# A change to a kernel

A Trainium2 kernel in Tile. Each change is traced through the code before it is run; then its result is given, and at the end why.

## The inputs

From the reference program:

~~~python
kernel_name = 'mk_macaron_d1_jaxref_r4_72aa84'
_drawn_inputs = setup_inputs
def setup_inputs(seed: int=0):
    np.random.seed(seed)
    _w = jnp.asarray
    def _L0_attn_setup():
        import jax, jax.numpy as jnp
        import numpy as np
        B, S, D = (2, 512, 512)
        N_HEADS, N_KV_HEADS = (16, 4)
        HEAD_DIM = D // N_HEADS
        def _apply_rope(xh, positions):
            Dh = xh.shape[-1]
            half = Dh // 2
            freqs = 1.0 / 10000.0 ** (jnp.arange(half, dtype=jnp.float32) / half)
            angles = positions[:, None].astype(jnp.float32) * freqs[None, :]
            cos, sin = (jnp.cos(angles), jnp.sin(angles))
            xp = xh.reshape(*xh.shape[:-1], half, 2)
            x0, x1 = (xp[..., 0], xp[..., 1])
            r0 = x0 * cos - x1 * sin
            r1 = x0 * sin + x1 * cos
            return jnp.stack([r0, r1], axis=-1).reshape(xh.shape)
        key = jax.random.key(seed)
        ks = jax.random.split(key, 5)
        x = jax.random.normal(ks[0], (B, S, D), dtype=jnp.float32)
        W_q = jax.random.normal(ks[1], (D, D), dtype=jnp.float32) * 0.02
        W_k = jax.random.normal(ks[2], (D, N_KV_HEADS * HEAD_DIM), dtype=jnp.float32) * 0.02
        W_v = jax.random.normal(ks[3], (D, N_KV_HEADS * HEAD_DIM), dtype=jnp.float32) * 0.02
        W_o = jax.random.normal(ks[4], (D, D), dtype=jnp.float32) * 0.02
        return {'x': x, 'W_q': W_q, 'W_k': W_k, 'W_v': W_v, 'W_o': W_o}
    _L0_attn_in = _L0_attn_setup()
    def _L0_ffn_setup():
        import jax, jax.numpy as jnp
        import numpy as np
        def _sparsify_2to4(h):
            B, S, I = h.shape
            g = h.reshape(B, S, I // 4, 4)
            a = jnp.abs(g)
            _, idx = jax.lax.top_k(a, 2)
            pos = jnp.arange(4)
            mask = (pos == idx[..., 0:1]) | (pos == idx[..., 1:2])
            return (g * mask.astype(g.dtype)).reshape(B, S, I)
        key = jax.random.key(seed)
        k1, k2, k3, k4 = jax.random.split(key, 4)
        B, S, H, I = (4, 512, 512, 2048)
        x = jax.random.normal(k1, (B, S, H), dtype=jnp.float32)
        w_gate = jax.random.normal(k2, (H, I), dtype=jnp.float32) / np.sqrt(H)
        w_up = jax.random.normal(k3, (H, I), dtype=jnp.float32) / np.sqrt(H)
        w_down = jax.random.normal(k4, (I, H), dtype=jnp.float32) / np.sqrt(I)
        return {'x': x, 'w_gate': w_gate, 'w_up': w_up, 'w_down': w_down}
    _L0_ffn_in = _L0_ffn_setup()
    _d = {'L0_attn_x': _L0_attn_in['x'], 'L0_attn_W_q': _L0_attn_in['W_q'], 'L0_attn_W_k': _L0_attn_in['W_k'], 'L0_attn_W_v': _L0_attn_in['W_v'], 'L0_attn_W_o': _L0_attn_in['W_o'], 'L0_ffn_w_gate': _L0_ffn_in['w_gate'], 'L0_ffn_w_up': _L0_ffn_in['w_up'], 'L0_ffn_w_down': _L0_ffn_in['w_down']}
    _x0 = _d['L0_attn_x']
    _d['L0_attn_x'] = jax.random.normal(jax.random.fold_in(jax.random.key(seed), 1), (8, 512, 512), dtype=_x0.dtype)
    del _x0
    return _d
def setup_inputs(seed=0):
    import zlib
    import numpy as np
    out = dict(_drawn_inputs(seed))
    spreads = {}
    factors = {'L0_attn_W_q': 8.0, 'L0_attn_W_k': 8.0, 'L0_attn_W_v': 5.002, 'L0_attn_W_o': 5.093}
    for name, (base, spread) in spreads.items():
        noise = np.random.default_rng([zlib.crc32(name.encode()), seed]).standard_normal(out[name].shape)
        drawn = base * np.exp(spread * noise) if base else spread * noise
        out[name] = jnp.asarray(drawn.astype(out[name].dtype))
    for name, factor in factors.items():
        out[name] = (out[name] * factor).astype(out[name].dtype)
    return out
~~~

## The kernel

This version passes the check below. Parts that the changes do not touch are left out, as marked.

~~~python
import math
from collections import deque
from contextlib import ExitStack
from functools import partial
import concourse.bass as bass
import concourse.tile as tile
from concourse import mybir
from concourse._compat import with_exitstack
from concourse.masks import make_identity
FP = mybir.dt.float32
BF = mybir.dt.bfloat16
AF = mybir.ActivationFunctionType
ALU = mybir.AluOpType
AX = mybir.AxisListType
PSUM = bass.MemoryType.PSUM
P = 128
N_HEADS, N_KV, HD = 16, 4, 32
EPS = 1e-5
SWAP = [i ^ 1 for i in range(32)]
# ... lines 20 to 32 left out
):
    nc = tc.nc
    B, S, D = x.shape
    ND = D // P
    NT = S // P
    NCH = w_gu.shape[0]
    KV = N_KV * HD
    HALF = S // 2
# ... lines 41 to 43 left out
    xtp = ctx.enter_context(tc.tile_pool(name="xtp", bufs=2))
# ... lines 45 to 48 left out
    cp = ctx.enter_context(tc.tile_pool(name="cp", bufs=2))
# ... lines 50 to 52 left out
    qkvp = ctx.enter_context(tc.tile_pool(name="qkvp", bufs=1))
    pp = ctx.enter_context(tc.tile_pool(name="pp", bufs=2))
    xnp = ctx.enter_context(tc.tile_pool(name="xnp", bufs=4))
# ... lines 56 to 58 left out
    ps_sc = ctx.enter_context(tc.tile_pool(name="ps_sc", bufs=1, space=PSUM))
    ps_acc = ctx.enter_context(tc.tile_pool(name="ps_acc", bufs=1, space=PSUM))
    ctx.enter_context(tc.manual_schedule())
    tokens = []
    for b in range(B):
        between = [dram.tile([S, D], FP, name=f"x{i}_{b}") for i in (1, 2)]
        tokens.append([x[b], *between, out[b]])
    def load_x(b, i):
        xb = xp.tile([P, NT, D], FP, tag="x", name="x")
        for t in range(NT):
            nc.sync.dma_start(out=xb[:, t, :], in_=tokens[b][i][t * P : (t + 1) * P, :])
        return xb
    Q11, Q12, Q22, Q21 = range(4)
    gu_sums = [dram.tile([P, 4, 2, ND // 2, P], FP, name=f"gu_{i}") for i in range(2 * NCH)]
    def load_gu(i, made):
        w = wgp.tile([P, 4, 2, ND // 2, P], FP, tag="w", name="w")
        t = wgp.tile([P, 4, 2, ND // 2, P], FP, tag="t", name="t")
        if made:
# ... lines 77 to 83 left out
    gu = {(0, 0, 0): load_gu(0, False)}
    ident = const.tile([P, P], FP, name="ident")
    make_identity(nc, ident)
    minus_half = const.tile([P, 1], FP, name="minus_half")
    nc.vector.memset(minus_half, -0.5)
    ones = const.tile([P, P], BF, name="ones")
    nc.vector.memset(ones, 1.0)
    ones32 = const.tile([P, HD], FP, name="ones32")
    nc.vector.memset(ones32, 1.0)
    dummy = const.tile([P, 2], FP, name="dummy")
    nc.vector.memset(dummy, 0.0)
# ... lines 95 to 120 stand in the diff
        def tile(self, shape, dtype, name):
            ensure(self.uses.popleft())
            self.uses.append([])
            return self.pool.tile(shape, dtype, tag=self.tag, name=name)
        def used(self, entry, back=0):
            self.uses[-1 - back].append(entry)
            return entry
    p_slots = Slots(pp, "p", 2)
    w_slots = Slots(work, "w", 2)
    row_slots = Slots(cp, "row", 2)
    corner_slots = Slots(cp, "corner", 2)
    wa_slots = Slots(wap, "wa", 1)
    sc_slots = Slots(ps_sc, "sc", 1)
    acc_slots = Slots(ps_acc, "acc", 1)
    banks = deque([i, [], 0.0] for i in range(3))
# ... lines 136 to 164 stand in the diff
        for t in range(NT):
            xn.append(xnp.tile([P, D], FP, tag=tag, name="xn"))
            if xb is None:
                nc.sync.dma_start(out=xn[t], in_=src[t * P : (t + 1) * P, :])
        mv = small.tile([P, NT, 2], FP, tag="mv", name="mv")
        rs = small.tile([P, 4, NT], FP, tag="rs", name="rs")
        def moments(t):
            st = small.tile([P, 6], FP, tag="st", name="st")
            nc.vector.bn_stats(out=st, in_=xn[t] if xb is None else xb[:, t, :])
            nc.vector.bn_aggr(out=mv[:, t, :], in_=st)
        def scales(ts):
            at = slice(ts[0], ts[-1] + 1)
            va, r0, q, nb = (rs[:, i, at] for i in range(4))
            nc.gpsimd.tensor_scalar(va, mv[:, at, 1], EPS, None, ALU.add)
            nc.gpsimd.tensor_tensor(r0, va, minus_half.to_broadcast([P, len(ts)]), ALU.pow)
            for _ in range(2):
                nc.gpsimd.tensor_tensor(q, r0, r0, ALU.mult)
                nc.gpsimd.tensor_tensor(q, q, va, ALU.mult)
                nc.gpsimd.tensor_scalar(q, q, -0.5, 1.5, ALU.mult, ALU.add)
                nc.gpsimd.tensor_tensor(r0, r0, q, ALU.mult)
            nc.gpsimd.tensor_tensor(nb, mv[:, at, 0], r0, ALU.mult)
# ... lines 186 to 221 stand in the diff
            function(AF.Sqrt)
            for t in range(NT + 1):
                if t < NT:
                    moments(t)
                    va = rs[:, 0, t : t + 1]
                    nc.vector.tensor_scalar(va, mv[:, t, 1:2], EPS, None, ALU.add)
                    nc.scalar.activation(va, va, AF.Sqrt)
                if t:
                    i = t - 1
                    nc.vector.reciprocal(rs[:, 1, i : i + 1], rs[:, 0, i : i + 1])
                    nc.vector.tensor_scalar(
                        xn[i], xb[:, i, :], mv[:, i, 0:1], rs[:, 1, i : i + 1], ALU.subtract, ALU.mult
                    )
# ... lines 235 to 289 stand in the diff
                if half == 0:
                    nc.gpsimd.tensor_tensor(sums[:, 2], h11, h12, ALU.add)
                else:
                    nc.gpsimd.tensor_tensor(sums[:, 1], h21, h22, ALU.add)
                    nc.gpsimd.tensor_tensor(sums[:, 0], h11, h22, ALU.add)
                    nc.gpsimd.tensor_tensor(h12, h12, h22, ALU.subtract)
                    nc.gpsimd.tensor_tensor(h21, h21, h11, ALU.subtract)
            thin["halves"] = half + 1
    def step():
        us, ready = thin["next"]
        thin["next"] = next(thin["steps"], None)
        takes("dve", us, ready)
    def need(halves):
        while thin["halves"] < halves and thin["next"]:
            step()
    def begin(steps):
        while thin["next"]:
            step()
        thin["steps"] = steps
        thin["next"] = next(steps)
# ... lines 310 to 312 left out
    PRODUCTS = (
# ... lines 314 to 317 left out
        ("11+22", "11+22", ((0, 0, 1), (1, 1, 1))),
        ("12-22", "21+22", ((0, 0, 1),)),
        ("21-11", "11+12", ((1, 1, 1),)),
    )
    SUMS = ("11+22", "12-22", "21-11", "11+12", "21+22")
    combined = {
        (g, name): dram.tile([P, 4, HD2], FP, name=f"wd_{g}_{i}")
        for g in range(NCH // 2)
        for i, name in enumerate(SUMS)
    }
    def combine_down():
# ... lines 329 to 336 stand in the diff
                op = ALU.add if name[2] == "+" else ALU.subtract
# ... lines 338 to 346 stand in the diff
        if (g, name) in combined:
            nc.sync.dma_start(out=w, in_=combined[g, name])
        else:
            i = int(name[0]) - 1
            for q in range(2):
                nc.sync.dma_start(
                    out=w[:, 2 * q : 2 * q + 2, :], in_=w_down[2 * g + q][:, i::2, i * HD2 : (i + 1) * HD2]
                )
        return w
    def ffn(b, final, last):
        xT = normed[b, final]["xT"]
        done = tokens[b][3 if final else 1]
        def store(xb, ts):
            for t in ts:
                nc.sync.dma_start(out=done[t * P : (t + 1) * P, :], in_=xb[:, t, :])
        def products(hs, g):
            operands = []
            def load():
                if len(operands) < len(PRODUCTS):
                    operands.append(down_weights(g, PRODUCTS[len(operands)][1]))
            def product(i):
                name, _, quarters = PRODUCTS[i]
                y = Bank([P, 2, HD2], "y")
                for t in range(2):
                    for n in range(4):
                        h, e = hs[n // 2]
                        if name in ("11+22", "21+22", "11+12"):
                            part = e[:, ("11+22", "21+22", "11+12").index(name), n % 2, :]
                        else:
                            row, col = int(name[0]) - 1, int(name[1]) - 1
                            part = h[:, 2 * (n % 2) + col, row * HALF : (row + 1) * HALF]
                        nc.tensor.matmul(
                            out=y.tile[:, t, :],
                            lhsT=part[:, t * P : (t + 1) * P],
                            rhs=operands[i][:, n, :],
# ... lines 382 to 388 stand in the diff
                    to = xb[:, 2 * half : 2 * half + 2, side * HD2 : (side + 1) * HD2]
                    nc.vector.scalar_tensor_tensor(to, y.tile, 0.5 * sign, to, ALU.mult, ALU.add)
# ... lines 391 to 397 stand in the diff
            return [(1 if i < 2 else 2, partial(product, i)) for i in range(len(PRODUCTS))]
        def down(h, w, c, t):
            xb = xs[b, final]
            y = Bank([P, D], "y")
            for r in range(4):
# ... lines 403 to 412 stand in the diff
            n = cols.stop - cols.start
            for m in range(2):
                ps = Bank([P, n], "gu")
                for k in range(ND):
                    q = ((Q11, Q12), (Q21, Q22))[r % 2][k // 2]
# ... lines 418 to 437 stand in the diff
                            out=bank.tile[:, m, :],
                            lhsT=lhs[:, m, k, :],
                            rhs=rhs[:, k, :],
                            start=(first and m == 0 and k == 0),
# ... lines 442 to 452 stand in the diff
            x = Bank([P, 2, HALF], "x")
# ... lines 454 to 460 stand in the diff
            yield 0.5
            product(x, sums[:, 1], ts[:, 1], False, end)
            end = at_right = copied(right, x.tile)
            yield 0.5
            product(v, sums[:, 3], b22, False, at_corner)
            v.free(end=add(right, v, at_right))
            yield 0.5
# ... lines 468 to 476 stand in the diff
            at_left = add(left, z, 0.0)
            z.free(end=at_left)
# ... lines 479 to 491 stand in the diff
                nc.vector.tensor_tensor(t[:, j], a, b, op)
# ... lines 493 to 499 stand in the diff
                    (2, w[:, Q11], w[:, Q21], ALU.subtract),
                    (3, w[:, Q12], t[:, 1], ALU.subtract),
                )
            ]
        opens = (b, final) == blocks[0]
        hs, last_one = [], []
        for c in range(NCH):
            plain = last and c >= NCH - 2
            h = hp.tile([P, 4, S], FP, tag="h", name="h")
            if plain:
                w_plain = p_slots.tile([P, 4, D], FP, "w_plain")
# ... lines 511 to 521 left out
            if last and c == NCH - 1:
                ws = [gu.pop((b, final, 2 * c))[0], load_gu(2 * c + 1, False)[0]]
# ... lines 524 to 529 left out
            else:
                for pair in range(2):
                    i = 2 * c + pair
                    w, sums = gu.pop((b, final, i))
                    ready = gu_made.pop(i, ())
                    following = after(b, final, i)
                    nb, nf, ni = following
                    same = (nb, nf) == (b, final)
                    if not (last and ni == 2 * NCH - 1):
                        gu[following] = load_gu(ni, not (opens and same or last and ni >= 2 * NCH - 2))
                    if opens and i == 0:
                        gu_made[0] = combine_gu(0, w, sums)
                        groups = (g for r in range(2) for g in hidden(h, w, r, slice(0, S)))
                        last_one = gu_made.pop(0)
                    else:
                        groups = woven(h, w, sums, 2 * pair, ready, last_one)
                    for k, g in enumerate(groups):
                        yield g
                        if k == 3 and opens and same:
                            gu_made[ni] = combine_gu(ni, *gu[following])
                        if pair == 1 and c % 2 == 0 and k in (3, 4):
                            yield from some(1)
                    if pair == 1:
                        begin(keep_two_of_four(h, list(last_one), e))
                        yield from some(5, False)
            if c == 0 and (b, final) not in xs:
                for entries in written.values():
                    ensure(entries)
                xs[b, final] = load_x(b, 2 if final else 0)
            hs.append((h, e))
            if plain:
                owed.extend((1 + t // 2, partial(down, h, w_plain, c, t)) for t in range(NT))
            elif c % 2:
                owed.extend(products(hs[-2:], c // 2))
    heads = [slice(kv * HD, (kv + 1) * HD) for kv in range(N_KV)]
    def attention(b):
        ensure(written[b, 0])
        wa = wa_slots.tile([P, ND, D + 2 * KV], FP, "wqkv")
# ... lines 568 to 571 left out
        cs = p_slots.tile([P, 4, S], FP, "cs")
        nc.sync.dma_start(out=cs[:, :2, :], in_=rope.rearrange("a p s -> p a s"))
        got = {}
        yield from layernorm_t(got, "xa", tokens[b][1])
        xT = got["xT"]
        qT = qkvp.tile([P, ND, S], FP, tag="qT", name="qT")
        kT = qkvp.tile([P, S], FP, tag="kT", name="kT")
        v = qkvp.tile([P, NT, KV], FP, tag="v", name="v")
        def projected(dst, col, scale):
            ps = Bank([P, S], "proj")
            for k in range(ND):
# ... lines 583 to 605 stand in the diff
            for k in range(ND):
                nc.tensor.matmul(
                    out=vps.tile[:, t, :],
                    lhsT=xT[:, k, t * P : (t + 1) * P],
                    rhs=wa[:, k, D + KV : D + 2 * KV],
                    start=(k == 0),
                    stop=(k == ND - 1),
                )
# ... lines 614 to 623 stand in the diff
                nc.tensor.matmul(
# ... lines 625 to 647 stand in the diff
            p = p_slots.tile([P, N_KV, S], FP, "p")
            for kv, rows in enumerate(heads):
                nc.tensor.matmul(
                    out=st[:, kv, :], lhsT=kT[rows, t * P : (t + 1) * P], rhs=qT[rows, c, :], start=True, stop=False
                )
# ... lines 653 to 664 stand in the diff
                    out=ops[rows, :], lhsT=v[:, t, rows], rhs=p[:, kv, :], start=(t == 0), stop=(t == NT - 1)
                )
            takes("pe", 1.1)
        def summed(p, before):
# ... lines 669 to 731 stand in the diff
            for k in range(ND):
# ... lines 733 to 755 stand in the diff
            return b, final, i + 1
        return *blocks[blocks.index((b, final)) + 1], 0
    def place(b, i):
        return WIDTH * blocks.index((b, i))
    sides = [(9, 25, 3 * NCH, combine_down)]
    for b, i in blocks[1:]:
        sides.append((place(b, i) - 12, place(b, i) - 2, NORM, partial(layernorm_t, normed[b, i], "xf", tokens[b][2 * i])))
    before = 0
    for b in range(B):
        left = place(B - 1, 1) - 13 - before
        first = max(before, place(b, 0) + WIDTH + 16)
        if first % WIDTH > 17:
            first += WIDTH - first % WIDTH
        last = min(place(b, 1) - 13, max(before + left / (B - b), first + 1.4 * WIDTH))
        assert last - first > ATTENTION * 0.8
        sides.append((first, last, ATTENTION, partial(attention, b)))
        before = last
    sides.sort(key=lambda s: s[0])
# ... lines 774 to 798 stand in the diff
    freqs = np.float32(1.0) / np.float32(10000.0) ** (np.arange(half, dtype=np.float32) / np.float32(half))
    angles = np.arange(seq, dtype=np.float32)[None, :] * np.repeat(freqs, 2)[:, None]
    sign = np.where(np.arange(HD) % 2 == 0, np.float32(-1), np.float32(1))[:, None]
    tables = np.stack([np.cos(angles), sign * np.sin(angles)])
    return np.ascontiguousarray(np.tile(tables, (1, P // HD, 1)).astype(np.float32))
def kernel(**inputs):
    import numpy as np
    import concourse.bacc as bacc
    from concourse.bass_utils import run_bass_kernel_spmd
    def given(name):
        return np.asarray(inputs[name])
    x = given("L0_attn_x")
    B, S, D = x.shape
# ... lines 812 to 815 left out
    gate_up = np.stack([gate_up[:, :, place, half] for place, half in ((0, 0), (0, 1), (1, 1), (1, 0))], axis=3)
    w_down = given("L0_ffn_w_down")
    laid_out = {
# ... lines 819 to 825 left out
        "rope": _rope_tables(S),
# ... lines 827 to 829 left out
    for name, a in laid_out.items():
        a = np.ascontiguousarray(a)
        arrays[f"in_{name}"] = a
        args.append(nc.dram_tensor(f"in_{name}", a.shape, mybir.dt.from_np(a.dtype), kind="ExternalInput").ap())
    args.append(nc.dram_tensor("out_0", (B, S, D), FP, kind="ExternalOutput").ap())
# ... lines 835 to 838 left out
~~~

## The check

Each version is built for the chip and then run in the instruction-level simulator with its race detector on. The run must end, and the outputs must be finite and agree with the reference within bounds. A version can fail by a data race, a semaphore race, a deadlock, NaN or inf, wrong values, a read of memory that it has not written, or a refusal by the build. The simulator fills memory that was never written with NaN and refuses most reads of bytes that still belong to an earlier tile. Tile gives a tile its slot at its first write; tiles of one tag take their slots in the order in which the code first writes them, while other ready work may be reordered; a deadlock over slots is found when the kernel is built.

## Change 1, to the kernel above

~~~diff
--- before.py
+++ after.py
@@ -95,26 +95,35 @@
     z = const.tile([P, NT, N_KV, HD], BF, name="z")
     nc.vector.memset(z, 0.0)
     identb = const.tile([P, P], BF, name="identb")
+    HEARD, TOLD = 0.2, 0.15
     at = {"pe": 0.0, "dve": 0.0, "act": 0.0}
-    put_off = deque()
+    urgent, put_off = deque(), deque()
     def takes(engine, us, ready=0.0):
         at[engine] = max(at[engine], ready) + us
         return at[engine]
+    def pe_heard():
+        return at["pe"] + HEARD
     class Later:
-        def __init__(self, us, does, ready=0.0):
-            self.us, self.does, self.ready, self.end = us, does, ready, None
+        def __init__(self, us, does, ready, queue):
+            self.us, self.does, self.ready, self.queue, self.end = us, does, ready, queue, None
         def run(self):
+            assert self.queue.popleft() is self
             self.does()
             self.end = takes("dve", self.us, self.ready)
-    def later(us, does, ready=None):
-        entry = Later(us, does, at["pe"] if ready is None else ready)
-        put_off.append(entry)
-        return entry
+        def fits(self, slack):
+            return max(at["dve"], self.ready) + self.us <= at["pe"] + slack
+    def later(us, does, ready=None, queue=put_off):
+        queue.append(Later(us, does, pe_heard() if ready is None else ready, queue))
+        return queue[-1]
+    def soon(us, does, ready=None):
+        return later(us, does, ready, urgent)
     def ensure(entries):
         for entry in entries:
             while entry.end is None:
-                put_off.popleft().run()
+                entry.queue[0].run()
         return max((entry.end for entry in entries), default=0.0)
+    def when(entries):
+        return max((math.inf if entry.end is None else entry.end for entry in entries), default=0.0)
     class Slots:
         def __init__(self, pool, tag, bufs):
             self.pool, self.tag, self.uses = pool, tag, deque([[] for _ in range(bufs)])
@@ -136,29 +145,31 @@
     class Bank:
         def __init__(self, shape, name, dtype=FP):
             self.slot = banks.popleft()
-            takes("pe", 0.0, max(self.slot[2], ensure(self.slot[1])))
+            takes("pe", 0.0, max(self.slot[2], ensure(self.slot[1])) + TOLD)
             self.slot[1:] = [], 0.0
             self.tile = ps_mm.tile(shape, dtype, tag=f"mm{self.slot[0]}", name=name)
         def free(self, entries=(), end=0.0):
             self.slot[1:] = list(entries), end
             banks.append(self.slot)
     def copied(dst, src):
-        act, dve = max(at["act"], at["pe"]) + 0.65, max(at["dve"], at["pe"]) + 0.75
-        if act < dve + 0.3:
+        act, dve = max(at["act"], pe_heard()) + 0.6, max(at["dve"], pe_heard()) + 0.62
+        if act < dve + 0.2:
             nc.scalar.copy(dst, src)
-            return takes("act", 0.65, at["pe"])
+            return takes("act", 0.6, pe_heard())
         nc.vector.tensor_copy(dst, src)
-        return takes("dve", 0.75, at["pe"])
+        return takes("dve", 0.62, pe_heard())
     def function(f):
         nc.scalar.activation(dummy[:, 1:2], dummy[:, 0:1], f)
-        takes("act", 1.5)
+        takes("act", 1.4)
     def transposed(parts):
         kind = parts[0].dtype
         tr = Bank([P, 4, P], "tr", kind)
         for c, part in enumerate(parts):
             nc.tensor.transpose(tr.tile[:, c, :], part, ident if kind == FP else identb)
-        takes("pe", 0.6)
+        takes("pe", 0.65 if kind == FP else 0.45)
         return tr
+    def now():
+        return 0.0
     def layernorm_t(got, tag, src=None, xb=None):
         got["xT"] = xT = xtp.tile([P, ND, S], FP, tag="xT", name="xT")
         xn = []
@@ -186,36 +197,38 @@
             nc.gpsimd.tensor_scalar(nb, nb, -1.0, None, ALU.mult)
         def normalise(t):
             nc.scalar.activation(xn[t], xn[t], AF.Identity, bias=rs[:, 3, t : t + 1], scale=rs[:, 1, t : t + 1])
-            takes("act", 0.85)
+            takes("act", 0.82)
         def turn(t):
             tr = transposed([xn[t][:, c * P : (c + 1) * P] for c in range(ND)])
             nc.scalar.copy(xT[:, :, t * P : (t + 1) * P], tr.tile)
-            tr.free(end=takes("act", 0.65, at["pe"]))
+            tr.free(end=takes("act", 0.6, pe_heard()))
         def sums():
             (b11, b12), (b21, b22) = ([xT[:, 2 * i : 2 * i + 2, j * HALF : (j + 1) * HALF] for j in range(2)] for i in range(2))
             got["sums"] = ts = tp.tile([P, 4, 2, HALF], FP, tag="ts", name="ts")
             got["made"] = [
-                later(0.75, partial(nc.vector.tensor_tensor, ts[:, i], a, b, ALU.subtract), at["act"])
+                later(0.62, partial(nc.vector.tensor_tensor, ts[:, i], a, b, ALU.subtract), at["act"])
                 for i, a, b in ((0, b12, b11), (1, b22, ts[:, 0]), (2, b22, b12), (3, b21, ts[:, 1]))
             ]
         if xb is None:
-            yield
-            yield
-            found = [later(0.95, partial(moments, t)) for t in (0, 1)]
-            yield
-            found += [later(0.95, partial(moments, t)) for t in (2, 3)]
+            yield now
+            yield now
+            found = [soon(0.9, partial(moments, t)) for t in (0, 1)]
+            yield now
+            found += [soon(0.9, partial(moments, t)) for t in (2, 3)]
+            yield partial(when, found[:2])
             ensure(found[:2])
             scales((0, 1))
-            yield
+            yield partial(when, found)
             ensure(found)
             scales((2, 3))
-            yield
+            yield now
             for t in range(NT):
                 normalise(t)
-                yield
+                end = at["act"]
+                yield now if t < NT - 1 else lambda: end
             for t in range(NT):
                 turn(t)
-                yield
+                yield now
             if tag == "xf":
                 sums()
         else:
@@ -235,55 +248,57 @@
                     turn(i)
             function(AF.Silu)
             sums()
-    def fill(slack=0.2):
+    def fill(slack=HEARD):
         while True:
             steps = thin["next"]
-            if put_off and max(at["dve"], put_off[0].ready) + put_off[0].us <= at["pe"] + slack:
-                put_off.popleft().run()
-            elif steps and max(at["dve"], steps[1]) + steps[0] <= at["pe"] + slack:
+            for queue in (urgent, put_off):
+                if queue and queue[0].fits(slack):
+                    queue[0].run()
+                    break
+            else:
+                if not steps or max(at["dve"], steps[1]) + steps[0] > at["pe"] + slack:
+                    return
                 step()
-            else:
-                return
     thin = {"steps": iter(()), "next": None, "halves": 2}
     def keep_two_of_four(h, made, sums=None, halves=(0, 1)):
         thin["halves"] = halves[0]
         def magnitudes(half):
             a = sp.tile([P, 4, HALF], FP, tag="a", name="a")
             nc.scalar.activation(a, h[:, :, half * HALF : (half + 1) * HALF], AF.Abs)
-            takes("act", 1.1)
+            takes("act", 1.06, at["dve"])
             return a
         yield 0.0, at["pe"] + 2.0
         ensure(made)
         a = magnitudes(halves[0])
         for half in halves:
             hh = h[:, :, half * HALF : (half + 1) * HALF]
-            yield 0.8, at["act"]
+            yield 0.7, at["act"]
             m = sp.tile([P, 8, HALF], BF, tag="m", name="m")
             g01, g23, g02, g13, g03, g12, s0, s1 = (m[:, i, :] for i in range(8))
             nc.vector.tensor_tensor(m[:, 0:2, :], a[:, 0:4:2, :], a[:, 1:4:2, :], ALU.is_ge)
-            yield 0.9, 0.0
+            yield 0.72, 0.0
             nc.vector.tensor_tensor(m[:, 2:4, :], a[:, 0:2, :], a[:, 2:4, :], ALU.is_ge)
-            yield 0.9, 0.0
+            yield 0.7, 0.0
             nc.vector.tensor_tensor(g03, a[:, 0, :], a[:, 3, :], ALU.is_ge)
             nc.vector.tensor_tensor(g12, a[:, 1, :], a[:, 2, :], ALU.is_ge)
             if half != halves[-1]:
                 a = magnitudes(half + 1)
-            yield 0.5, 0.0
+            yield 0.4, 0.0
             nc.vector.tensor_tensor(s0, g01, g02, ALU.add)
             nc.vector.tensor_tensor(s1, g12, g13, ALU.add)
-            yield 0.5, 0.0
+            yield 0.4, 0.0
             nc.vector.tensor_tensor(s0, s0, g03, ALU.add)
             nc.vector.tensor_tensor(s1, s1, g01, ALU.subtract)
-            yield 0.5, 0.0
+            yield 0.4, 0.0
             nc.vector.tensor_tensor(g02, g02, g12, ALU.add)
             nc.vector.tensor_tensor(g03, g03, g13, ALU.add)
-            yield 0.5, 0.0
+            yield 0.4, 0.0
             nc.vector.tensor_tensor(g02, g23, g02, ALU.subtract)
             nc.vector.tensor_tensor(g03, g03, g23, ALU.add)
             for r, (s, op, n) in enumerate(
                 ((s0, ALU.is_ge, 2.0), (s1, ALU.is_ge, 1.0), (g02, ALU.is_ge, 0.0), (g03, ALU.is_le, 1.0))
             ):
-                yield 0.45, 0.0
+                yield 0.36, 0.0
                 nc.vector.scalar_tensor_tensor(hh[:, r, :], s, n, hh[:, r, :], op, ALU.mult)
             if sums is not None:
                 (h11, h21), (h12, h22) = ([h[:, i::2, :HALF], h[:, i::2, HALF:]] for i in range(2))
@@ -329,8 +344,8 @@
         for c in range(NCH):
             raw = p_slots.tile([P, 4, D], FP, "raw")
             nc.sync.dma_start(out=raw, in_=w_down[c])
-            yield
-            yield
+            yield now
+            yield now
             quarter = {f"{i + 1}{j + 1}": raw[:, i::2, j * HD2 : (j + 1) * HD2] for i in range(2) for j in range(2)}
             sums = wa_slots.tile([P, 6, 2, HD2], FP, "sums")
             def combine(i, name, c=c, quarter=quarter, sums=sums):
@@ -338,9 +353,9 @@
                 nc.vector.tensor_tensor(sums[:, i], quarter[name[:2]], quarter[name[3:]], op)
                 nc.sync.dma_start(out=combined[c // 2, name][:, c % 2 * 2 : c % 2 * 2 + 2, :], in_=sums[:, i])
             for i, name in enumerate(SUMS):
-                made = later(0.95, partial(combine, i, name))
+                made = later(0.7, partial(combine, i, name))
             p_slots.used(wa_slots.used(made))
-            yield
+            yield now
         ensure([made])
     def down_weights(g, name):
         w = wdp.tile([P, 4, HD2], FP, tag="wd", name="wd")
@@ -382,7 +397,7 @@
                             start=(n == 0),
                             stop=(n == 3),
                         )
-                takes("pe", 3.45)
+                takes("pe", 3.69)
                 load()
                 xb = xs[b, final]
                 def add(half, side, sign, ends):
@@ -391,7 +406,7 @@
                     if ends and g == NCH // 2 - 1 and i >= 5:
                         store(xb, (0, 1) if i == 5 else (2, 3))
                 fill()
-                y.free([later(0.75, partial(add, *to, to == quarters[-1])) for to in quarters])
+                y.free([soon(0.62, partial(add, *to, to == quarters[-1])) for to in quarters])
                 written[b, final] = y.slot[1]
             for _ in range(3):
                 load()
@@ -403,10 +418,10 @@
                 nc.tensor.matmul(
                     out=y.tile, lhsT=h[:, r, t * P : (t + 1) * P], rhs=w[:, r, :], start=(r == 0), stop=(r == 3)
                 )
-            takes("pe", 3.45)
+            takes("pe", 3.62)
             fill()
             nc.vector.scalar_tensor_tensor(xb[:, t, :], y.tile, 0.5, xb[:, t, :], ALU.mult, ALU.add)
-            y.free(end=takes("dve", 0.75, at["pe"]))
+            y.free(end=takes("dve", 0.62, pe_heard()))
             if c == NCH - 1:
                 store(xb, (t,))
         def hidden(h, w, r, cols):
@@ -418,20 +433,20 @@
                     nc.tensor.matmul(
                         out=ps.tile, lhsT=w[:, q, m, k % 2, :], rhs=xT[:, k, cols], start=(k == 0), stop=(k == ND - 1)
                     )
-                takes("pe", 3.45 * n / S)
+                takes("pe", 3.62 * n / S)
                 fill()
                 if m == 0:
                     nc.scalar.activation(h[:, r, cols], ps.tile, AF.Silu)
-                    ps.free(end=takes("act", 0.65, at["pe"]))
+                    ps.free(end=takes("act", 0.6, pe_heard()))
                 else:
                     nc.vector.tensor_tensor(h[:, r, cols], h[:, r, cols], ps.tile, ALU.mult)
-                    ps.free(end=takes("dve", 0.75, max(at["pe"], at["act"])))
+                    ps.free(end=takes("dve", 0.62, max(pe_heard(), at["act"])))
                 yield n / S
         def woven(h, w, sums, r, made, last_one):
             ts = normed[b, final]["sums"]
             b11, b21, b22 = xT[:, 0:2, :HALF], xT[:, 2:4, :HALF], xT[:, 2:4, HALF:]
             def product(bank, lhs, rhs, first, ready=0.0):
-                takes("pe", 0.0, ready)
+                takes("pe", 0.0, ready + TOLD)
                 for m in range(2):
                     for k in range(2):
                         nc.tensor.matmul(
@@ -442,11 +457,11 @@
                             stop=(k == 1),
                             skip_group_check=True,
                         )
-                takes("pe", 1.75)
+                takes("pe", 1.83)
                 fill()
             def add(to, bank, ready):
                 nc.vector.tensor_tensor(to, bank.tile, to, ALU.add)
-                return takes("dve", 0.75, max(at["pe"], ready))
+                return takes("dve", 0.62, max(pe_heard(), ready))
             row = row_slots.tile([P, 2, S], FP, "row")
             corner = corner_slots.tile([P, 2, HALF], FP, "corner")
             left, right = row[:, :, :HALF], row[:, :, HALF:]
@@ -454,7 +469,7 @@
             product(x, w[:, Q11], b11, True)
             end = copied(left, x.tile)
             yield 0.5
-            takes("pe", 0.0, ensure(normed[b, final].pop("made", ())))
+            takes("pe", 0.0, ensure(normed[b, final].pop("made", ())) + TOLD)
             v = Bank([P, 2, HALF], "v")
             product(v, sums[:, 0], ts[:, 0], True, ensure(made))
             at_corner = copied(corner, v.tile)
@@ -468,9 +483,9 @@
             product(x, sums[:, 2], ts[:, 2], False, end)
             end = add(corner, x, at_corner)
             nc.scalar.activation(h[:, r + 1, HALF:], corner[:, 0, :], AF.Silu)
-            takes("act", 0.45, end)
+            takes("act", 0.4, end)
             multiply = partial(nc.vector.tensor_tensor, h[:, r + 1, HALF:], h[:, r + 1, HALF:], corner[:, 1, :], ALU.mult)
-            corner_slots.used(later(0.45, multiply, at["act"]))
+            corner_slots.used(later(0.36, multiply, at["act"]))
             yield 0.5
             z = Bank([P, 2, HALF], "z")
             product(z, w[:, Q12], b21, True)
@@ -479,13 +494,13 @@
             yield 0.5
             product(x, w[:, Q22], ts[:, 3], False, end)
             nc.scalar.activation(h[:, r + 1, :HALF], x.tile[:, 0, :], AF.Silu)
-            takes("act", 0.45, at["pe"])
+            takes("act", 0.38, pe_heard())
             multiply = partial(nc.vector.tensor_tensor, h[:, r + 1, :HALF], h[:, r + 1, :HALF], x.tile[:, 1, :], ALU.mult)
-            x.free([later(0.45, multiply, at["act"])])
+            x.free([soon(0.36, multiply, at["act"])])
             nc.scalar.activation(h[:, r, :], row[:, 0, :], AF.Silu)
-            takes("act", 0.65, at_left)
+            takes("act", 0.62, at_left)
             multiply = partial(nc.vector.tensor_tensor, h[:, r, :], h[:, r, :], row[:, 1, :], ALU.mult)
-            last_one[:] = [row_slots.used(later(0.75, multiply, at["act"]))]
+            last_one[:] = [row_slots.used(later(0.65, multiply, at["act"]))]
             yield 0.5
         def combine_gu(i, w, t):
             def one(j, a, b, op):
@@ -493,7 +508,7 @@
                 if j == 3:
                     nc.sync.dma_start(out=gu_sums[i], in_=t)
             return [
-                later(0.95, partial(one, j, a, b, op))
+                later(0.62, partial(one, j, a, b, op))
                 for j, a, b, op in (
                     (0, w[:, Q21], w[:, Q22], ALU.add),
                     (1, t[:, 0], w[:, Q11], ALU.subtract),
@@ -583,23 +598,23 @@
                 nc.tensor.matmul(
                     out=ps.tile, lhsT=wa[:, k, col : col + P], rhs=xT[:, k, :], start=(k == 0), stop=(k == ND - 1)
                 )
-            takes("pe", 3.45)
+            takes("pe", 3.62)
             fill()
             sw = w_slots.tile([P, S], FP, "sw")
-            later(0.8, partial(nc.vector.stream_shuffle, sw, ps.tile, SWAP))
-            read = later(
-                0.75, partial(nc.vector.scalar_tensor_tensor, dst, ps.tile, scale, cs[:, 0, :], ALU.mult, ALU.mult)
+            soon(0.65, partial(nc.vector.stream_shuffle, sw, ps.tile, SWAP))
+            read = soon(
+                0.62, partial(nc.vector.scalar_tensor_tensor, dst, ps.tile, scale, cs[:, 0, :], ALU.mult, ALU.mult)
             )
             ps.free([read])
-            later(0.75, partial(nc.vector.scalar_tensor_tensor, sw, sw, scale, cs[:, 1, :], ALU.mult, ALU.mult))
-            made = later(0.75, partial(nc.vector.tensor_tensor, dst, dst, sw, ALU.add))
+            soon(0.65, partial(nc.vector.scalar_tensor_tensor, sw, sw, scale, cs[:, 1, :], ALU.mult, ALU.mult))
+            made = soon(0.65, partial(nc.vector.tensor_tensor, dst, dst, sw, ALU.add))
             return [p_slots.used(w_slots.used(made))]
         of_k = projected(kT, D, 1.0)
-        yield
+        yield now
         of_q = []
         for c in range(ND):
             of_q.append(projected(qT[:, c, :], c * P, 1.0 / math.sqrt(HD)))
-            yield
+            yield now
         ensure(of_q[-1])
         vps = Bank([P, NT, KV], "vps")
         for t in range(NT):
@@ -614,10 +629,10 @@
         takes("pe", 3.75)
         fill()
         nc.scalar.copy(v, vps.tile)
-        vps.free(end=takes("act", 0.65, at["pe"]))
+        vps.free(end=takes("act", 0.6, pe_heard()))
         wo = wa_slots.tile([P, ND, D + 2 * KV], FP, "wo")
         nc.sync.dma_start(out=wo[:, :, :D], in_=w_o.rearrange("(c p) n -> p c n", p=P))
-        yield
+        yield partial(when, of_k + of_q[0])
         def scores(c, t, nm):
             sc = sc_slots.tile([P, N_KV, S], FP, "sc")
             for kv, rows in enumerate(heads):
@@ -625,23 +640,24 @@
                     out=sc[:, kv, :], lhsT=qT[rows, c, t * P : (t + 1) * P], rhs=kT[rows, :], start=True, stop=True
                 )
             takes("pe", 1.15)
+            found = []
             for two in (slice(0, 2), slice(2, 4)):
-                found = later(
-                    1.25, partial(nc.vector.tensor_reduce, nm[:, t, two], sc[:, two, :], AX.X, ALU.max, negate=True)
-                )
-            return [sc_slots.used(found)]
+                found.append(soon(
+                    1.14, partial(nc.vector.tensor_reduce, nm[:, t, two], sc[:, two, :], AX.X, ALU.max, negate=True)
+                ))
+            return [sc_slots.used(found[-1])]
         def in_pieces(nm):
             def pieces():
                 nc.vector.tensor_copy(z[:, :, :, 0], nm)
                 for i in (1, 2):
                     nc.vector.tensor_tensor(nm, nm, z[:, :, :, i - 1], ALU.subtract)
                     nc.vector.tensor_copy(z[:, :, :, i], nm)
-            return [later(1.3, pieces)]
+            return [soon(1.15, pieces)]
         def pieces_by_row():
             tr = transposed([z[:, t, :, :].rearrange("p h d -> p (h d)") for t in range(NT)])
             mT = small.tile([P, S], BF, tag="mT", name="mT", bufs=1)
             nc.scalar.copy(mT, tr.tile.rearrange("p t q -> p (t q)"))
-            tr.free(end=takes("act", 0.65, at["pe"]))
+            tr.free(end=takes("act", 0.6, pe_heard()))
             return mT
         def exponentials(c, t, mT):
             st = sc_slots.tile([P, N_KV, S], FP, "st")
@@ -653,12 +669,12 @@
             for kv in range(N_KV):
                 rows = slice(kv * HD, kv * HD + 3)
                 nc.tensor.matmul(out=st[:, kv, :], lhsT=ones[rows, :], rhs=mT[rows, :], start=False, stop=True)
-            takes("pe", 1.6)
+            takes("pe", 1.45)
             function(AF.Exp)
             nc.scalar.activation(p, st, AF.Exp)
-            takes("act", 1.95, at["pe"])
+            end = takes("act", 1.88, pe_heard())
             function(AF.Silu)
-            return p
+            return p, end
         def weighted(t, ops, p):
             for kv, rows in enumerate(heads):
                 nc.tensor.matmul(
@@ -669,63 +685,65 @@
             if before is None:
                 return []
             for two in (slice(0, 2), slice(2, 4)):
-                made = later(1.25, partial(nc.vector.tensor_tensor, p[:, two], p[:, two], before[:, two], ALU.add))
+                made = later(1.17, partial(nc.vector.tensor_tensor, p[:, two], p[:, two], before[:, two], ALU.add))
             return [p_slots.used(p_slots.used(made), 1)]
         def divided(c, ops, p, sums):
             ensure(sums)
             den = Bank([P, S], "den")
             for kv, rows in enumerate(heads):
                 nc.tensor.matmul(out=den.tile[rows, :], lhsT=ones32, rhs=p[:, kv, :], start=True, stop=True)
-            takes("pe", 1.1)
+            takes("pe", 1.6)
             rT = w_slots.tile([P, S], FP, "rT")
             nc.scalar.activation(rT, den.tile, AF.Ln)
-            den.free(end=takes("act", 2.0, at["pe"]))
+            den.free(end=takes("act", 1.9, pe_heard()))
             nc.scalar.activation(rT, rT, AF.Exp, scale=-1.0)
-            takes("act", 2.0)
+            takes("act", 1.95)
             function(AF.Silu)
-            made = later(0.75, partial(nc.vector.tensor_tensor, qT[:, c, :], ops, rT, ALU.mult), at["act"])
+            made = later(0.65, partial(nc.vector.tensor_tensor, qT[:, c, :], ops, rT, ALU.mult), at["act"])
             return [acc_slots.used(w_slots.used(made))]
         def maxima():
             return small.tile([P, NT, N_KV], FP, tag="nm", name="nm")
         nm = maxima()
         ensure(of_k + of_q[0])
         for t in range(NT):
-            scores(0, t, nm)
-            yield
+            found = scores(0, t, nm)
+            yield partial(when, found)
         pieces = in_pieces(nm)
-        yield
-        last = None
+        yield partial(when, pieces)
+        last, end = None, 0.0
         for c in range(ND):
             ensure(pieces)
             mT = pieces_by_row()
+            turned = at["act"]
             nm = maxima()
             p = before = None
-            sums = []
+            found, sums = [], []
             for t in range(NT):
                 if t:
                     if t == 1:
                         ops = acc_slots.tile([P, S], FP, "ops")
                     weighted(t - 1, ops, p)
                 if c + 1 < ND:
-                    scores(c + 1, t, nm)
+                    found = scores(c + 1, t, nm)
                 if t:
                     sums = summed(p, before)
                 elif last is not None:
                     out_of = divided(*last)
-                yield
-                before, p = p, exponentials(c, t, mT)
-                yield
+                yield partial(lambda f, turned: max(when(f), turned), found, turned)
+                before = p
+                p, end = exponentials(c, t, mT)
+                yield partial(lambda end: end, end)
             weighted(NT - 1, ops, p)
             if c + 1 < ND:
                 pieces = in_pieces(nm)
             last = (c, ops, p, summed(p, before))
-            yield
+            yield partial(when, pieces + last[3])
         xts = []
         for t in range(NT):
             xts.append(xnp.tile([P, D], FP, tag="xa", name="xt"))
             nc.sync.dma_start(out=xts[t], in_=tokens[b][1][t * P : (t + 1) * P, :])
         out_of = divided(*last)
-        yield
+        yield partial(when, out_of)
         ensure(out_of)
         for t, xt in enumerate(xts):
             y = Bank([P, D], "y")
@@ -733,23 +751,23 @@
                 nc.tensor.matmul(
                     out=y.tile, lhsT=qT[:, k, t * P : (t + 1) * P], rhs=wo[:, k, :D], start=(k == 0), stop=(k == ND - 1)
                 )
-            takes("pe", 3.45)
+            takes("pe", 3.65)
             fill()
             def add(t=t, xt=xt, y=y):
                 nc.vector.tensor_tensor(xt, y.tile, xt, ALU.add)
                 nc.sync.dma_start(out=tokens[b][2][t * P : (t + 1) * P, :], in_=xt)
-            made = [later(0.75, add)]
+            made = [soon(0.62, add)]
             y.free(made)
             if t == NT - 1:
                 ensure(made)
-            yield
+            yield now
     normed = {(b, i): {} for b in range(B) for i in range(2)}
     blocks = [(0, 0), (1, 0)]
     for b in range(2, B):
         blocks += [(b, 0), (b - 2, 1)]
     blocks += [(B - 2, 1), (B - 1, 1)]
     WIDTH = 7 * NCH + 7 * NCH // 2
-    NORM = 5 + 2 * NT
+    NORM = 6 + 2 * NT
     ATTENTION = NORM + ND + 2 + NT + 1 + ND * (2 * NT + 1) + 1 + NT
     def after(b, final, i):
         if i + 1 < 2 * NCH:
@@ -774,25 +792,28 @@
     for _ in layernorm_t(normed[0, 0], "xf", xb=xs[0, 0]):
         pass
     nc.scalar.copy(identb, ident)
+    LATE = 3.0
     n, running = 6.5, []
     for b, i in blocks:
         for groups in ffn(b, i, (b, i) == blocks[-1]):
             n += groups
             while sides and sides[0][0] <= n:
                 first, last, steps, stage = sides.pop(0)
-                running.append([first, last, steps, stage(), 0])
+                running.append([first, last, steps, stage(), 0, now])
             for side in list(running):
-                if side[4] < side[2] * min(1.0, (n - side[0]) / (side[1] - side[0])):
+                first, last, steps, stage, done, ready = side
+                due = first + (last - first) * done / steps
+                if n > due and (ready() <= at["pe"] + TOLD or n > due + LATE):
                     side[4] += 1
-                    next(side[3])
+                    side[5] = next(stage)
                     fill()
-                    if side[4] == side[2]:
-                        assert next(side[3], None) is None
+                    if side[4] == steps:
+                        assert next(stage, None) is None
                         running.remove(side)
     for halves, y in owed:
         need(halves)
         y()
-    assert not put_off
+    assert not put_off and not urgent
 def _rope_tables(seq):
     import numpy as np
     half = HD // 2
~~~

### Trace

1. Hunks in order.
 - Scheduler: `urgent` joins `put_off`; `Later` holds its queue; `ensure` pops only `entry.queue[0]`; `when` returns inf for an entry not run.
 - `Bank`, `copied`, `function`, `transposed`: new time constants only, on the same three PSUM banks.
 - `layernorm_t`: moments go to `urgent`; one extra yield; yields carry readiness.
 - `fill`: tries urgent, then put_off, then a thinning step.
 - `keep_two_of_four`: costs only; `combine_down`: costs and `yield now`.
 - `products`: quarter adds go through `soon`; `down`, `hidden`: costs.
 - `woven`: the multiply reading `x.tile[:, 1, :]` becomes `soon`; the corner and row multiplies stay `later`.
 - `projected`, `scores`, `in_pieces`, final attention add: `soon`; `summed`, `divided`: `later`.
 - Driver: a side step runs when due and ready, or past due by `LATE` 3.0; `NORM` is 6 + 2 * NT.

2. Legality of operands. Each moved callable is the same DVE instruction on the same tile as before. The new constants only feed the Python time model. No shape, dtype, pool or engine changes, so no build rule is touched here.

3. Does the step count match? In `layernorm_t` with `xb is None`, the yields are now, now, now, when(0,1), when(all), now, four from normalise and four from turn: 6 + 8 = 14. `NORM` with NT = 4 is 14. Attention keeps its count, since each old `yield` is replaced by one. The assertion `next(stage, None) is None` is satisfied.

4. What does the second queue change? Tile derives dependencies from the order in which instructions are emitted. A consumer emitted before its producer gets a WAR edge instead of a RAW edge, so it reads the older value legitimately. With one FIFO, `ensure([last])` emitted everything queued before it. Now it emits only earlier entries of the same queue. Each consumer must therefore name an entry in each queue that it depends on.

5. Attention chain. `projected` puts the shuffle, dst write, sw multiply and add in urgent in that order; `ensure(of_q[-1])` flushes them all. The two `scores` reductions are followed by `in_pieces` in urgent too, and `ensure(pieces)` covers both. `sc_slots.used(found[-1])` protects the score tile. The `summed` entries for a `p` are in put_off, and `divided` ensures its sums. `out_of` is in put_off behind the earlier `divided` products, so all four qT chunks are emitted before the output matmuls. This chain is closed.

6. Layernorm and down projection. `ensure(found[:2])` precedes `scales((0, 1))`, and `ensure(found)` precedes the second. The `made` subtractions sit in one queue and the last is ensured before `ts` is read. In `products`, all adds are urgent; for i = 5 and 6 the store is inside the last quarter's add, after all earlier adds in FIFO order. The reload does `ensure(entries)` on `written`. Closed.

7. Hidden activations. The end of `woven` emits, for row r+1:
 `x.free([soon(0.36, multiply, at["act"])])`, which makes h[:, r+1, :HALF] = silu(gate) * up.
 Then `last_one[:] = [row_slots.used(later(0.65, multiply, at["act"]))]` covers h[:, r, :].
 The consumer is `begin(keep_two_of_four(h, list(last_one), e))`, whose first resumption runs `ensure(made)` and `a = magnitudes(halves[0])`, an Abs over h[:, :, 0:256], all four rows. Previously the x multiply stood before the row multiply in the one FIFO. Now `made` names only a put_off entry. Does anything else force the urgent multiply first?

8. Candidate closers. The bank entry forces it when that slot is reused. After woven the ring is v, z, x, so the next woven takes v's slot for x and z's slot for v, and reaches the old x slot only at its own z. That is after several products of 1.83 each. The first thinning step asks only pe0 + 2.0 <= pe + 0.2, met after one 1.83 product. Bank reuse therefore comes too late.

9. Does `fill` always run urgent first? It runs it only if `fits`. The urgent head may be a 1.14 reduction left by `scores`, needing dve <= pe - 0.94, while the first thinning step costs 0.0 and needs dve <= pe + 0.2. Alternatively the multiply waits on ACT. Take exponentials issued just before the last product: Exp switch 1.4, Exp 1.88, Silu switch 1.4 can put `act` about 2.3 beyond pe after that product. Then the multiply's ready is about pe + 2.7 and it fits from pe + 2.86, but the step fits at pe + 1.83. In that window put_off's row multiply is also not ready, so `fill` reaches `step()`. `ensure(made)` pops put_off only, and Abs is emitted while the x multiply is still queued.

10. Middle trip consequence. ACT reads silu(gate) without the up factor for 256 tokens of row 3 in the chunk, and the comparisons build a two-of-four mask from it. The multiply is emitted afterwards with ordinary ordering edges, so there is no race and no NaN. The kept pair is wrong wherever the up factor changes the ranking. On the first chunk of block (0, 0) attention is absent, so the backlog is small and the order holds; over the blocks with attention running, the window recurs many times. Whether it is hit depends on exact clocks, and `some` is left out.

11. Side delays. A `when` of inf may hold attention up to 3.0 past due. The last three steps are prompt but run one per group, so completion may pass `last` by about 1. The final layernorm starts at `place - 12` against `last <= place - 13`, a margin of one. The next attention can start at `before` with `wa` at one slot. This is a thinner margin than before, but it needs nearly the full delay.

12. Weighing. The missing urgent member in `last_one` is a real ordering hole guarded only by modelled time, and its result is finite wrong selection. The late attention tail is a weaker second. If the clocks never open either, the version passes. The forecast leans to wrong values.

Verdict before the run: it gives wrong values (chance of passing: 40 in 100).

### Result

The version deadlocked.

~~~text
DeadlockException: Deadlock detected!
Tile xn_5287 (needed by I-5288, InstDMACopy from kernel.py::179) is waiting for a slot of tag 'xa' of pool 'xnp' (bufs=4); all of that tag's slots are held by xn_5283, xn_5285, xt_5215, xt_5217.
If the tiles on a line above must be live at the same time, raise bufs= for their tag or give some of them another tag.
  line 856, in kernel: with tile.TileContext(nc) as tc:
~~~

## Trying a fix

Step 11 saw that an attention may run past `last`, but not this tag. `xn_5283`, `xn_5285` and the waiting `xn_5287` are the next attention's loads; `xt_5215` and `xt_5217` are the previous attention's last two. `I-5288` stands on the sync queue before the store in `add` that frees `xt_5215`, so neither can go. The driver line with `n > due + LATE` lets a step slip by 3.0, after which only one step per group is made up, while the next `first` may equal `last`. A repair can finish a side at `last`, before its successor's first step; this also guards the final layernorm's read and its `sums`. Two more orders now rest on modelled time: step 7's missing entry, and the longer `NORM`, which puts `turn` at 205.14 before the `vps` step at 205.73, with two `xT` slots.

~~~diff
--- before.py
+++ after.py
@@ -497,9 +497,10 @@
             takes("act", 0.38, pe_heard())
             multiply = partial(nc.vector.tensor_tensor, h[:, r + 1, :HALF], h[:, r + 1, :HALF], x.tile[:, 1, :], ALU.mult)
-            x.free([soon(0.36, multiply, at["act"])])
+            half_made = soon(0.36, multiply, at["act"])
+            x.free([half_made])
             nc.scalar.activation(h[:, r, :], row[:, 0, :], AF.Silu)
             takes("act", 0.62, at_left)
             multiply = partial(nc.vector.tensor_tensor, h[:, r, :], h[:, r, :], row[:, 1, :], ALU.mult)
-            last_one[:] = [row_slots.used(later(0.65, multiply, at["act"]))]
+            last_one[:] = [half_made, row_slots.used(later(0.65, multiply, at["act"]))]
             yield 0.5
         def combine_gu(i, w, t):
@@ -778,5 +779,5 @@
     sides = [(9, 25, 3 * NCH, combine_down)]
     for b, i in blocks[1:]:
-        sides.append((place(b, i) - 12, place(b, i) - 2, NORM, partial(layernorm_t, normed[b, i], "xf", tokens[b][2 * i])))
+        sides.append((place(b, i) - 11, place(b, i) - 1, NORM, partial(layernorm_t, normed[b, i], "xf", tokens[b][2 * i])))
     before = 0
     for b in range(B):
@@ -804,8 +805,9 @@
                 first, last, steps, stage, done, ready = side
                 due = first + (last - first) * done / steps
-                if n > due and (ready() <= at["pe"] + TOLD or n > due + LATE):
-                    side[4] += 1
-                    side[5] = next(stage)
-                    fill()
+                if n >= last or n > due and (ready() <= at["pe"] + TOLD or n > due + LATE):
+                    for _ in range(steps - done if n >= last else 1):
+                        side[4] += 1
+                        side[5] = next(stage)
+                        fill()
                     if side[4] == steps:
                         assert next(stage, None) is None
~~~

Older sides stand first in `running`, so at `n >= last` an attention emits all its remaining steps, stores included, before its successor loads. The start at -11 moves `turn` to 206.14, behind the `vps` step, and still ends before the block. The added entry orders the x multiply before Abs. The risks are a late step elsewhere that holds a slot too long, such as `xT`, and a use in the left-out lines. The printed orders close, so passing is more likely than not. Chance of passing: 77 in 100.

The patched version passed the check.

The run confirms that the build no longer deadlocks and that the outputs agree; the patched version was not run on a chip. The patch cures the fault, giving up the readiness wait at `last`. The added entry and the -11 start were not tested alone. "Two more orders now rest on modelled time" is inexact for `turn` against `vps`: the places given for them, 205.14 and 205.73, are in the group count `n`, and that count already decided the order before the change. Letting an attention begin only once the previous one has left `running` should also keep its loads behind those stores.

## Why change 1 failed

The deciding order is that in which the code puts DMAs on the sync queue: the next attention's loads came before the previous one's last stores, whose tiles held the slots. The message does not name the image. For image 1, which runs from 126 to 185 while image 2 begins at 185, ATTENTION 66 gives a pace of 59 / 66 = 0.89 (NCH 4). The step after `yield partial(when, out_of)` is then due at last - 3.58 and may run near last - 0.58; in groups of 0.5 the final two then come near last + 0.42 and last + 0.92. Before the change the count rule ignored readiness, which brought the last step before `last`.

On a chip. The build stops while the instructions are being ordered, so no program exists and nothing reaches a chip.

The trace in hindsight. Step 11 stood at the fault and left it: "The next attention can start at `before` with `wa` at one slot", "it needs nearly the full delay". It computed an overrun of about 1 past `last`, then spoke of a thinner margin, though attention to attention has none where the next `first` equals `last`. Of what the two stages share it named only `wa`. The same tag in `xnp.tile([P, D], FP, tag="xa", name="xt")` and `layernorm_t(got, "xa", tokens[b][1])`, with bufs=4, shows the cycle. Step 5 closed the attention chain only within one attention, and step 12 ranked the late tail second. Step 3's "Attention keeps its count" holds only for the attention's own yields: with the extra one of `layernorm_t`, ATTENTION goes from 65 to 66. Step 2's claim that the constants only feed the time model, with no engine change, is too strong: in `copied` the modelled clocks choose between `nc.scalar.copy` and `nc.vector.tensor_copy`.

Steps 7 and 8 describe a real ordering hole: `last_one` omitted the urgent multiply. The patched version names it there through `half_made`. Whether the hole would have given wrong values was not run, since the deadlock at build time came first.

To carry over. When a change lets a software-scheduled stage run late, compare its new latest end with the next stage's start, and list every tag both use. If the next stage's loads can be written before the previous one's last readers, full slots can deadlock the build.
